# A change to a kernel

A Trainium2 kernel in raw Bass. Each change is traced through the code before it is run; then its result is given, and at the end why.

## The inputs

The reference program's inputs, by name, type and shape:

~~~text
x: float32 [96, 1024]
src: int32 [1632]
dst: int32 [1632]
edge_type_5: int32 [1632]
L0_gnn_edge_type_weights: float32 [4]
L0_gnn_wq: float32 [1024, 1024]
L0_gnn_bq: float32 [1024]
L0_gnn_wk: float32 [1024, 1024]
L0_gnn_bk: float32 [1024]
L0_gnn_wv: float32 [1024, 1024]
L0_gnn_bv: float32 [1024]
L0_gnn_wiq: float32 [1024, 1024]
L0_gnn_biq: float32 [1024]
L0_gnn_wik: float32 [1024, 1024]
L0_gnn_bik: float32 [1024]
L0_gnn_wiv: float32 [1024, 1024]
L0_gnn_biv: float32 [1024]
L0_gnn_wo: float32 [1024, 1024]
L0_gnn_bo: float32 [1024]
L1_gnn_W_self0: float32 [1024, 1024]
L1_gnn_W_neigh0: float32 [1024, 1024]
L1_gnn_b0: float32 [1024]
L1_gnn_W_self1: float32 [1024, 1024]
L1_gnn_W_neigh1: float32 [1024, 1024]
L1_gnn_b1: float32 [1024]
L2_gnn_W: float32 [1024, 1024]
L2_gnn_b: float32 [1024]
L3_gnn_W1: float32 [1024, 256]
L3_gnn_b1: float32 [256]
L3_gnn_W2: float32 [256, 1024]
L3_gnn_b2: float32 [1024]
~~~

## The kernel

This version passes the check below. Parts that the changes do not touch are left out, as marked.

~~~python
import concourse.bass as bass
from concourse import mybir
from contextlib import ExitStack
N, D, F = 96, 1024, 256
P = 128
KC = D // P
H, DH = 16, 64
NE, EC = 1632, 17
HB = D // 2
HC = KC // 2
TW = HC * N
SR, BR = 44, 76
LN_EPS = 1e-5
SCALE = 1.0 / DH ** 0.5
NO_EDGE = -1.0e30
TRI = 32768.0
UNITS, UNIT = 50, 2 * D
RAW, RING = 5, 10
Q, K, V, Q2, K2, V2, O, SAGE0, SAGE1, GCN2, GCN3A, GCN3B = range(12)
FIRST_UNIT = {Q: 0, K: 4, V: 8, Q2: 12, K2: 16, V2: 20, O: 24, SAGE0: 28, SAGE1: 36, GCN2: 44, GCN3A: 48, GCN3B: 49}
CHUNKS = 2 * UNITS
BY_DVE = 1
BEFORE = {i: 2 * u for i, u in FIRST_UNIT.items()}
EVENTS = [("h0T", 2), ("eqA", 2), ("eqB", 2), ("qT", 2), ("voids", 1), ("kT", 2), ("keyA", 2), ("keyB", 2),
          ("counts", 1), ("vT", 2), ("degrees", 1), ("q2T", 2), ("k2T", 2), ("scores0", 2), ("scores1", 2), ("probsT0", 2), ("probsT1", 2),
          ("headsT", 2), ("h1T", 2), ("mean1T", 2), ("rowsum", 1), ("hiddenT", 2), ("mean2T", 2), ("h2T", 2),
          ("h3T", 2), ("gT", 1)]
def bank_fills():
    count, out = [0] * 8, {}
    for t, (name, halves) in enumerate(EVENTS):
        for j in range(halves):
            b = 4 + 2 * (t % 2) + j
            count[b] += 1
            out[name, j] = (b, count[b])
    return out
FILL = bank_fills()
for _i in range(12):
    for _j in range(2):
        FILL[_i, _j] = (2 * (_i % 2) + _j, _i // 2 + 1)
WARM = {"h0T": 10, "eqA": 3, "h1T": 14, "hiddenT": 2, "h2T": 14, "h3T": 14}
PIECES = [(0, 5), (5, 9), (9, 13), (13, 17)]
ACT_HI = ["h0T", "qT", "kT", "vT", "headsT", "h1T", "mean1T", "hiddenT", "mean2T", "h2T", "h3T", "gT"]
HI_COUNT = {}
for _name in ACT_HI:
    for _j in range(1 if _name == "gT" else 2):
        HI_COUNT[_name, _j] = len(HI_COUNT) + 1
def gnn_kernel(nc, x_in, weights, biases, edges, edge_w, out):
    f32, f32r, bf16, i32 = mybir.dt.float32, mybir.dt.float32r, mybir.dt.bfloat16, mybir.dt.int32
    ALU, ACT, AX = mybir.AluOpType, mybir.ActivationFunctionType, mybir.AxisListType
    ctx = ExitStack()
    with ctx:
        def sb(name, shape, dt=f32):
            return ctx.enter_context(nc.sbuf_tensor(name, shape, dt))
        def sem(name):
            return ctx.enter_context(nc.semaphore(name))
        raw = sb("raw", [P, RAW, 2, D])
        w_hi = sb("w_hi", [P, RING, D], f32r)
        w_lo = sb("w_lo", [P, RING, D], f32r)
        x = sb("x", [N, D])
        h = sb("h", [N, D])
        ev = sb("ev", [N, 2, D])
        a_hi = sb("a_hi", [P, 3, KC, N], f32r)
        a_lo = sb("a_lo", [P, 3, KC, N], f32r)
        q2T = sb("q2T", [P, KC, N])
        k2T = sb("k2T", [P, KC, N])
        S = sb("S", [N, EC, N])
        PT = sb("PT", [N, EC, N])
# ... lines 68 to 78 left out
        ident = sb("ident", [N, N])
# ... lines 80 to 100 left out
        C = sb("C", [N, 2, N])
# ... lines 102 to 108 left out
        stats = sb("stats", [N, 2, 6])
# ... lines 110 to 116 left out
        psum = [ctx.enter_context(nc.psum_tensor(f"bank{b}", [P, HB], f32)) for b in range(8)]
# ... lines 118 to 121 left out
        hi_ready = sem("hi_ready")
        first_hi = sem("first_hi")
        ring_free = sem("ring_free")
        full = [sem(f"full{b}") for b in range(8)]
        drained = [sem(f"drained{b}") for b in range(8)]
        act_hi = sem("act_hi")
        centered = sem("centered")
        scaled = sem("scaled")
        eps_ready, var_ready, std_ready = sem("eps_ready"), sem("var_ready"), sem("std_ready")
        cleared, bias_hi, bias_lo = sem("cleared"), sem("bias_hi"), sem("bias_lo")
        warm_ready, sel_f_ready, sel_ready, ident_ready = sem("warm_ready"), sem("sel_f_ready"), sem("sel_ready"), sem("ident_ready")
        diag_ready, tri_ready, live_ready = sem("diag_ready"), sem("tri_ready"), sem("live_ready")
        onehots_ready, keys_ready = sem("onehots_ready"), sem("keys_ready")
        kind_ready, ew_ready, mask_ready = sem("kind_ready"), sem("ew_ready"), sem("mask_ready")
        mdeg_ready, sdeg_ready, dis_ready = sem("mdeg_ready"), sem("sdeg_ready"), sem("dis_ready")
        A1_ready, A23_ready = sem("A1_ready"), sem("A23_ready")
        max_ready, exp_ready, inverse_ready = sem("max_ready"), sem("exp_ready"), sem("inverse_ready")
        probs_ready = sem("probs_ready")
        pool_step, dve_step, act_step = sem("pool_step"), sem("dve_step"), sem("act_step")
        out_ready, stored = sem("out_ready"), sem("stored")
        def tcols(j):
            return slice(j * HC, (j + 1) * HC)
        def hcols(j):
            return slice(j * HB, (j + 1) * HB)
        def tview(b, rows=P, k=HC):
            return psum[b][0:rows, 0:k * N].rearrange("p (c n) -> p c n", n=N)
        block = ctx.enter_context(nc.Block())
        @block.sync
        def _(sp):
            for j in range(2):
                sp.dma_start(x[:, hcols(j)], x_in[:, hcols(j)]).then_inc(x_loaded[j], 16)
            def load(u, r):
                sp.dma_start(raw[:, r, :, :].rearrange("p c n -> p (c n)"), weights[u]).then_inc(raw_loaded[r], 16)
            load(0, 0)
            sp.dma_start(edges_i[:, :, :], edges).then_inc(edges_loaded, 16)
            sp.wait_ge(cleared, 1)
            for p in (0, 32, 64):
                sp.dma_start(b_raw[p:p + 12, :], biases).then_inc(biases_loaded, 16)
            sp.dma_start(ew[:, :], edge_w.to_broadcast([N, 4])).then_inc(ew_loaded, 16)
            for r in range(1, RAW):
                load(r, r)
            with sp.Fori(1, UNITS // RAW) as turn:
                for r in range(RAW):
                    sp.wait_ge(raw_used[r], turn * 2)
                    load(turn * RAW + r, r)
            for j in range(2):
                sp.wait_ge(out_ready, j + 1)
                sp.dma_start(out[:, hcols(j)], x[:, hcols(j)]).then_inc(stored, 16)
            sp.wait_ge(stored, 32)
        @block.gpsimd
        def _(pool):
            steps = [0]
            def step(ins):
                steps[0] += 1
                ins.then_inc(pool_step, 1)
                pool.wait_ge(pool_step, steps[0])
            g = nc.gpsimd
            step(g.memset(ident[:, :], 0.0))
            g.affine_select(out=ident[:, :], in_=ident[:, :], compare_op=ALU.not_equal, fill=1.0, base=0,
                            pattern=[[-1, N]], channel_multiplier=1).then_inc(ident_ready, 1)
            step(g.memset(sel_f, 0.0))
# ... lines 183 to 250 left out
            for k, (cc, AT) in enumerate(((1, A2T), (0, A3T))):
# ... lines 252 to 254 left out
                g.tensor_scalar(AT[:, :], atmp[:, 2 * k + 1, :], dis[:, 1, 2 * N + by:2 * N + by + 1], 0.0,
                                ALU.mult, ALU.add).then_inc(A23_ready, 1)
        @block.scalar
        def _(act):
            a = nc.scalar
            steps, done = [0], [BY_DVE]
            def step(ins):
                steps[0] += 1
                ins.then_inc(act_step, 1)
                act.wait_ge(act_step, steps[0])
            def weights_hi(upto):
                while done[0] < min(upto, CHUNKS):
                    s = done[0]
                    u, c = divmod(s, 2)
                    if c == 0 or s == BY_DVE:
                        act.wait_ge(raw_loaded[u % RAW], 16 * (u // RAW + 1))
                    if s >= RING:
                        act.wait_ge(ring_free, s - RING + 1)
                    a.activation(w_hi[:, s % RING, :], raw[:, u % RAW, c, :], ACT.Copy).then_inc(hi_ready, 1)
                    done[0] += 1
            def wait_full(key):
                b, n = FILL[key]
                act.wait_ge(full[b], n)
                return b
            def copy_out(i, halves=(0, 1), func=ACT.Copy, cols=HB):
                for j in halves:
                    b = wait_full((i, j))
                    a.activation(ev[:, i % 2, j * HB:j * HB + cols], psum[b][0:N, 0:cols], func)\
                        .then_inc(drained[b], 1)
            def acts_hi(name, slot, halves=(0, 1), k=HC):
                for j in halves:
                    b = wait_full((name, j))
                    a.activation(a_hi[:, slot, j * HC:j * HC + k, :], tview(b, k=k), ACT.Copy).then_inc(act_hi, 1)
            def transposed_out(name, j, tile, scale=1.0):
                b = wait_full((name, j))
                a.activation(tile[:, tcols(j), :], tview(b), ACT.Copy, scale=scale).then_inc(drained[b], 1)
            def norm(layer):
                act.wait_ge(var_ready, layer + 1)
                a.activation(std[:, 0:1], mv[:, 1:2], ACT.Sqrt, bias=eps[:, :]).then_inc(std_ready, 1)
            act.wait_ge(eps_ready, 1)
            a.activation(early[:, :], eps[:, :], ACT.Sqrt)
            norm(0)
            act.wait_ge(sel_f_ready, 1)
            a.activation(sel[:, :, :], sel_f, ACT.Copy).then_inc(sel_ready, 1)
            acts_hi("h0T", 0, (0,))
            weights_hi(2)
            acts_hi("h0T", 0, (1,))
            weights_hi(3)
            act.wait_ge(biases_loaded, 48)
            a.activation(b_parts[:, :], b_raw, ACT.Copy).then_inc(bias_hi, 1)
            weights_hi(BEFORE[K] + 2)
            copy_out(Q)
            weights_hi(BEFORE[V] + 1)
            acts_hi("qT", 1)
            weights_hi(BEFORE[V] + 4)
            copy_out(K)
            weights_hi(BEFORE[Q2] + 3)
# ... lines 312 to 314 left out
            weights_hi(BEFORE[Q2] + 7)
            act.wait_ge(ew_loaded, 16)
            step(a.activation(ews[:, 0, :], ew[:, :], ACT.Abs))
            step(a.activation(ews[:, 1, :], ews[:, 0, :], ACT.Exp, scale=-1.0))
            step(a.activation(ews[:, 2, :], ews[:, 1, :], ACT.Ln, bias=1.0))
            weights_hi(BEFORE[K2] + 4)
            acts_hi("vT", 0)
            weights_hi(BEFORE[K2] + 5)
            copy_out(Q2)
            weights_hi(BEFORE[V2] + 4)
            transposed_out("q2T", 0, q2T, SCALE)
            transposed_out("q2T", 1, q2T, SCALE)
            weights_hi(BEFORE[V2] + 7)
            copy_out(K2)
            transposed_out("k2T", 0, k2T)
            weights_hi(BEFORE[V2] + 7)
            for p in range(4):
                b, _ = FILL[f"scores{p // 2}", p % 2]
                act.wait_ge(max_ready, p + 1)
                for c in range(4):
                    hh = 4 * p + c
                    a.activation(S[:, hh, :], psum[b][0:N, c * N:(c + 1) * N], ACT.Exp, bias=nmax[:, hh:hh + 1],
                                 accum_out=rsum[:, 0, hh:hh + 1]).then_inc(exp_ready if c < 3 else drained[b], 1)
                weights_hi(BEFORE[V2] + 8 + 2 * p)
            copy_out(V2, (0,))
            for p in (0, 2):
                b = wait_full((f"probsT{p // 2}", p % 2))
                a.activation(PT[:, 4 * p:4 * p + 4, :], tview(b, N), ACT.Copy).then_inc(drained[b], 1)
            acts_hi("headsT", 1)
            weights_hi(BEFORE[SAGE0] + 3)
            norm(1)
            weights_hi(BEFORE[SAGE0] + 4)
            acts_hi("h1T", 2)
            acts_hi("mean1T", 0)
            b, n = FILL["degrees", 0]
            act.wait_ge(drained[b], n)
            a.activation(dis[:, 0, :], deg[:, :], ACT.Sqrt).then_inc(sdeg_ready, 1)
            weights_hi(BEFORE[SAGE1] + 3)
            copy_out(SAGE0, (0,), ACT.Relu)
            weights_hi(BEFORE[SAGE1] + 3)
            acts_hi("hiddenT", 1)
            acts_hi("mean2T", 2)
            weights_hi(BEFORE[GCN2] + 3)
            norm(2)
            weights_hi(BEFORE[GCN2] + 4)
            acts_hi("h2T", 0)
            weights_hi(BEFORE[GCN3A] + 3)
            norm(3)
            acts_hi("h3T", 1)
            weights_hi(CHUNKS)
            copy_out(GCN3A, (0,), ACT.Relu, F)
            acts_hi("gT", 2, (0,), 2)
        @block.vector
        def _(dve):
            v = nc.vector
            steps, done = [0], [0]
            def step(ins):
                steps[0] += 1
                ins.then_inc(dve_step, 1)
                dve.wait_ge(dve_step, steps[0])
            def weights_lo(upto):
                while done[0] < min(upto, CHUNKS):
                    s = done[0]
                    u, c = divmod(s, 2)
                    if s < BY_DVE:
                        dve.wait_ge(first_hi, s + 1)
                    else:
                        dve.wait_ge(hi_ready, s - BY_DVE + 1)
                    v.tensor_tensor(w_lo[:, s % RING, :], raw[:, u % RAW, c, :], w_hi[:, s % RING, :].bitcast(f32),
                                    ALU.subtract).then_inc(raw_used[u % RAW], 1)
                    done[0] += 1
            def wait_full(key):
                b, n = FILL[key]
                dve.wait_ge(full[b], n)
                return b
            def copy_out(i, j):
                b = wait_full((i, j))
                v.tensor_copy(ev[:, i % 2, hcols(j)], psum[b][0:N, :]).then_inc(drained[b], 1)
            def acts_lo(name, slot, halves=(0, 1), k=HC):
                for j in halves:
                    b, _ = FILL[name, j]
                    dve.wait_ge(act_hi, HI_COUNT[name, j])
                    v.tensor_tensor(a_lo[:, slot, j * HC:j * HC + k, :], tview(b, k=k),
                                    a_hi[:, slot, j * HC:j * HC + k, :].bitcast(f32), ALU.subtract)\
                        .then_inc(drained[b], 1)
            def transposed_out(name, j, tile):
                b = wait_full((name, j))
                v.tensor_copy(tile[:, tcols(j), :], tview(b)).then_inc(drained[b], 1)
            def residual(i):
                for j in range(2):
                    b = wait_full((i, j))
                    v.tensor_tensor(x[:, hcols(j)], psum[b][0:N, :], x[:, hcols(j)], ALU.add).then_inc(drained[b], 1)
                    dve.wait_ge(drained[b], FILL[i, j][1])
                    ins = v.bn_stats(stats[:, j, :], x[:, hcols(j)])
                    if j == 1:
                        step(ins)
                    else:
                        ins.then_inc(dve_step, 1)
                        steps[0] += 1
            def norm(layer, matrices):
                v.bn_aggr(mv[:, :], stats[:, :, :].rearrange("p a b -> p (a b)")).then_inc(var_ready, 1)
                dve.wait_ge(var_ready, layer + 1)
                v.tensor_scalar(h[:, hcols(0)], x[:, hcols(0)], mv[:, 0:1], 0.0, ALU.subtract, ALU.max)\
                    .then_inc(centered, 1)
                dve.wait_ge(std_ready, layer + 1)
                step(v.reciprocal(std[:, 1:2], std[:, 0:1]))
                for n, M in enumerate(matrices):
                    v.tensor_scalar(scaled_m[:, n, :], M[:, :], std[:, 1:2], None, ALU.mult).then_inc(scaled, 1)
                    if n == 0:
                        v.tensor_scalar(h[:, hcols(1)], x[:, hcols(1)], mv[:, 0:1], 0.0, ALU.subtract, ALU.max)\
                            .then_inc(centered, 1)
            v.memset(eps[:, :], LN_EPS).then_inc(eps_ready, 1)
            v.memset(warm[:, :], 0.0).then_inc(warm_ready, 1)
            v.memset(b_raw, 0.0).then_inc(cleared, 1)
            step(v.memset(rs[:, :].bitcast(f32), 0.0))
            for j in range(2):
                dve.wait_ge(x_loaded[j], 16)
                step(v.bn_stats(stats[:, j, :], x[:, hcols(j)]))
            dve.wait_ge(ident_ready, 1)
            norm(0, (ident,))
            dve.wait_ge(raw_loaded[0], 16)
            for s in range(BY_DVE):
                v.tensor_copy(w_hi[:, s, :], raw[:, 0, s, :]).then_inc(first_hi, 1)
            weights_lo(1)
            acts_lo("h0T", 0, (0,))
            weights_lo(2)
            acts_lo("h0T", 0, (1,))
            weights_lo(BEFORE[K] + 4)
            def mark_same(name, p):
                c0, c1 = PIECES[p]
                b = wait_full((name, p % 2))
                v.tensor_tensor(same[:, c0:c1, :], tview(b, N, c1 - c0),
                                pair[:, c0:c1].unsqueeze(2).to_broadcast([N, c1 - c0, N]), ALU.is_equal)\
                    .then_inc(drained[b], 1)
            dve.wait_ge(diag_ready, 1)
            mark_same("eqA", 0)
            mark_same("eqA", 1)
# ... lines 452 to 457 left out
            b = wait_full(("voids", 0))
            v.tensor_scalar(live[:, :], psum[b][0:N, 0:EC], 0.0, None, ALU.is_equal).then_inc(drained[b], 1)
            dve.wait_ge(drained[b], FILL["voids", 0][1])
            v.tensor_tensor(live[:, :], live[:, :], key[:, :], ALU.mult).then_inc(live_ready, 1)
            weights_lo(BEFORE[Q2] + 2)
            acts_lo("kT", 2)
            def last_keys(name, p):
                c0, c1 = PIECES[p]
                b = wait_full((name, p % 2))
                v.tensor_reduce(out=kmax[:, p, :], in_=tview(b, N, c1 - c0).rearrange("p c d -> p d c"), axis=AX.X,
                                op=ALU.max).then_inc(drained[b], 1)
            weights_lo(BEFORE[Q2] + 4)
            last_keys("keyA", 0)
# ... lines 471 to 474 left out
            for p in range(4):
                b, n = FILL[("keyA", "keyB")[p // 2], p % 2]
                dve.wait_ge(drained[b], n)
            step(v.tensor_tensor(kmax[:, 0:2, :], kmax[:, 0:2, :], kmax[:, 2:4, :], ALU.max))
            step(v.tensor_tensor(kmax[:, 0, :], kmax[:, 0, :], kmax[:, 1, :], ALU.max))
            step(v.tensor_copy(kind_i[:, 0, :], kmax[:, 0, :]))
            step(v.tensor_scalar(kind_i[:, 1, :], kind_i[:, 0, :], 7, None, ALU.bitwise_and))
            v.tensor_copy(kind[:, :], kind_i[:, 1, :]).then_inc(kind_ready, 1)
            dve.wait_ge(act_step, 3)
            v.scalar_tensor_tensor(ews[:, 3, :], ew[:, :], 0.0, ews[:, 2, :], ALU.max, ALU.add).then_inc(ew_ready, 1)
            weights_lo(BEFORE[Q2] + 7)
            b = wait_full(("counts", 0))
            v.tensor_copy(C[:, :, :], tview(b, N, 2)).then_inc(drained[b], 1)
            weights_lo(BEFORE[K2] + 2)
            acts_lo("vT", 0)
# ... lines 490 to 492 left out
            v.reciprocal(mdeg[:, 1, :], mdeg[:, 0, :]).then_inc(mdeg_ready, 1)
            v.tensor_scalar(deg[:, :], psum[b][0:N, 0:2 * N + 2], 1.0, None, ALU.add).then_inc(drained[b], 1)
            weights_lo(BEFORE[V2] + 5)
            transposed_out("k2T", 1, k2T)
            weights_lo(BEFORE[V2] + 6)
            def sums_inverted(p):
                heads = slice(4 * p, 4 * p + 4)
                dve.wait_ge(exp_ready, 3 * p + 3)
                b, n = FILL[f"scores{p // 2}", p % 2]
                dve.wait_ge(drained[b], n)
                v.reciprocal(rsum[:, 1, heads], rsum[:, 0, heads]).then_inc(inverse_ready, 1)
            for p in range(4):
                b = wait_full((f"scores{p // 2}", p % 2))
                v.tensor_reduce(out=nmax[:, 4 * p:4 * p + 4], in_=tview(b, N), axis=AX.X, op=ALU.max, negate=True)\
                    .then_inc(max_ready, 1)
                if p >= 1:
                    weights_lo(BEFORE[V2] + 6 + p)
                    sums_inverted(p - 1)
            weights_lo(BEFORE[V2] + 10)
            sums_inverted(3)
            weights_lo(BEFORE[O] + 3)
            copy_out(V2, 1)
            for p in (1, 3):
                b = wait_full((f"probsT{p // 2}", p % 2))
                v.tensor_copy(PT[:, 4 * p:4 * p + 4, :], tview(b, N)).then_inc(drained[b], 1)
            acts_lo("headsT", 1)
            weights_lo(BEFORE[SAGE0] + 2)
            residual(O)
            dve.wait_ge(A1_ready, 1)
            norm(1, (ident, A1T))
            weights_lo(BEFORE[SAGE0] + 4)
            acts_lo("h1T", 2)
            acts_lo("mean1T", 0)
            dve.wait_ge(sdeg_ready, 1)
            v.reciprocal(dis[:, 1, :], dis[:, 0, :]).then_inc(dis_ready, 1)
            weights_lo(BEFORE[SAGE0] + 8)
            b = wait_full(("rowsum", 0))
            for p in (0, 32):
                step(v.tensor_copy(rs[p:p + 12, :], psum[b][0:12, 0:N]))
            v.tensor_tensor(rs[64:76, :], psum[b][0:12, 0:N], rs[0:12, :].bitcast(f32), ALU.subtract)\
                .then_inc(drained[b], 1)
            weights_lo(BEFORE[SAGE1] + 2)
            b = wait_full((SAGE0, 1))
            v.tensor_scalar(ev[:, SAGE0 % 2, hcols(1)], psum[b][0:N, :], 0.0, None, ALU.max).then_inc(drained[b], 1)
            weights_lo(BEFORE[SAGE1] + 3)
            acts_lo("hiddenT", 1)
            acts_lo("mean2T", 2)
            weights_lo(BEFORE[GCN2] + 2)
            residual(SAGE1)
            dve.wait_ge(A23_ready, 2)
            norm(2, (A2T,))
            weights_lo(BEFORE[GCN2] + 4)
            acts_lo("h2T", 0)
            weights_lo(BEFORE[GCN3A] + 2)
            residual(GCN2)
            norm(3, (A3T,))
            weights_lo(BEFORE[GCN3A] + 3)
            acts_lo("h3T", 1)
            weights_lo(CHUNKS)
            acts_lo("gT", 2, (0,), 2)
            for j in range(2):
                b = wait_full((GCN3B, j))
                v.tensor_tensor(x[:, hcols(j)], psum[b][0:N, :], x[:, hcols(j)], ALU.add).then_inc(out_ready, 1)
        @block.tensor
        def _(pe):
            t = nc.tensor
            owed = [False]
            def refill(key):
                b, n = FILL[key]
                if n > 1:
                    pe.wait_ge(drained[b], n - 1)
                return b
            def wait_drained(key):
                b, n = FILL[key]
                pe.wait_ge(drained[b], n)
            def bias(i, opens=True):
                halves, cols = (1, F) if i == GCN3A else (2, HB)
                for j in range(halves):
                    b = refill((i, j))
                    if i == GCN2:
                        if j == 0:
                            wait_drained(("rowsum", 0))
                        lhs, rows = rs[:, :], BR
                    else:
                        lhs, rows = sel[:, i, :], SR
                    ins = t.matmul(psum[b][0:N, 0:cols], lhs, b_parts[0:rows, j * HB:j * HB + cols], start=opens,
                                   stop=False)
                    if owed[0]:
                        ins.then_inc(ring_free, 1)
                        owed[0] = False
            def keep_warm(name, count=None):
                b = refill((name, 0))
                for _ in range(count or WARM[name]):
                    t.matmul(psum[b][0:N, :], warm[:, 0:N], warm[:, :], start=True, stop=True)
            def wait_high(key):
                pe.wait_ge(act_hi, HI_COUNT[key])
            def product(i, slot, ready, first=0, last=True, begin=0, end=KC, opens=False):
                g0 = 2 * (FIRST_UNIT[i] + first)
                banks = [FILL[i, j][0] for j in range(2)]
                def term(k, n, j, start=False, stop=False):
                    lhs, rhs = ((a_hi, w_hi), (a_hi, w_lo), (a_lo, w_hi))[n]
                    return t.matmul(psum[banks[j]][0:N, :], lhs[:, slot, k, :], rhs[:, (g0 + k) % RING, hcols(j)],
                                    start=start, stop=stop)
                k = begin
                while k < end:
                    if k % HC == 0 and k > 0:
                        wait_drained((ready, k // HC))
                    if k == 0:
                        wait_high((ready, 0))
                        for kk in (0, 1):
                            wait_split(g0 + kk)
                            for n in (0, 1):
                                for j in range(2):
                                    term(kk, n, j, start=opens and kk == n == 0)
                        wait_drained((ready, 0))
                        for kk in (0, 1):
                            for j in range(2):
                                ins = term(kk, 2, j)
                            ins.then_inc(ring_free, 1)
                        k += 2
                    elif last and k == KC - 2:
                        for kk in (k, k + 1):
                            wait_split(g0 + kk)
                        for j in range(2):
                            for kk in (k, k + 1):
                                for n in range(3):
                                    ins = term(kk, n, j, stop=(kk == KC - 1 and n == 2))
                                if kk == k and j == 1:
                                    ins.then_inc(ring_free, 1)
                            ins.then_inc(full[banks[j]], 1)
                        owed[0] = True
                        k += 2
                    else:
                        wait_split(g0 + k)
                        for n in range(3):
                            for j in range(2):
                                ins = term(k, n, j)
                        ins.then_inc(ring_free, 1)
                        k += 1
            def wait_split(g):
                u, c = divmod(g, 2)
                pe.wait_ge(raw_used[u % RAW], 2 * (u // RAW) + c + 1)
            def transpose(name, tile, j):
                b = refill((name, j))
                for c in range(HC):
                    k = j * HC + c
                    ins = t.transpose(psum[b][:, c * N:(c + 1) * N], tile[:, k * P:(k + 1) * P], ident[:, :])
                ins.then_inc(full[b], 1)
            def aggregate(name, tile, AT, halves=2, k=HC, layer=None):
                for j in range(halves):
                    if layer is not None:
                        pe.wait_ge(centered, 2 * layer + j + 1)
                    b = refill((name, j))
                    for c in range(k):
                        kk = j * HC + c
                        ins = t.matmul(psum[b][:, c * N:(c + 1) * N], tile[:, kk * P:(kk + 1) * P], AT, start=True,
                                       stop=True)
                    ins.then_inc(full[b], 1)
            def transpose_result(name, i):
                for j in range(2):
                    wait_drained((i, j))
                    transpose(name, ev[:, i % 2, :], j)
            def compare_pairs(name, p):
                c0, c1 = PIECES[p]
                b = refill((name, p % 2))
                o = psum[b][0:N, 0:(c1 - c0) * N]
                t.matmul(o, ones[:, :], diag[:, c0:c1, :].rearrange("p c n -> p (c n)"), start=True, stop=False)
                t.matmul(o.rearrange("p (c n) -> p c n", n=N), ident_b[:, :],
                         tri_b[:, :].unsqueeze(1).to_broadcast([N, c1 - c0, N]), start=False, stop=True)\
                    .then_inc(full[b], 1)
            def pair_keys(name, p):
                c0, c1 = PIECES[p]
                b = refill((name, p % 2))
                for c in range(c0, c1):
                    ins = t.matmul(psum[b][0:N, (c - c0) * N:(c - c0 + 1) * N], oh_src[:, c, :], oh_key[:, c, :],
                                   start=True, stop=True)
                ins.then_inc(full[b], 1)
            pe.wait_ge(warm_ready, 1)
            keep_warm("h0T")
            pe.wait_ge(scaled, 1)
            aggregate("h0T", h, scaled_m[:, 0, :], layer=0)
            keep_warm("eqA")
            product(Q, 0, "h0T", end=2, last=False, opens=True)
            keep_warm("eqA", 1)
            product(Q, 0, "h0T", begin=2, end=6, last=False)
            pe.wait_ge(sel_ready, 1)
            pe.wait_ge(bias_lo, 1)
            bias(Q, opens=False)
            product(Q, 0, "h0T", begin=6)
            pe.wait_ge(ident_ready, 1)
            bias(K)
            product(K, 0, "h0T", end=2, last=False)
            pe.wait_ge(diag_ready, 1)
            pe.wait_ge(tri_ready, 1)
            for p in (0, 1):
                compare_pairs("eqA", p)
# ... lines 689 to 706 left out
            product(Q2, 1, "qT", end=2, last=False)
            pe.wait_ge(onehots_ready, 2 * EC)
            pe.wait_ge(keys_ready, 1)
            for p in (0, 1):
                pair_keys("keyA", p)
# ... lines 712 to 734 left out
            product(K2, 2, "kT", begin=6)
            bias(V2)
            product(V2, 0, "vT", end=2, last=False)
            transpose_result("k2T", K2)
            product(V2, 0, "vT", begin=2, end=3, last=False)
            pe.wait_ge(mask_ready, 1)
            for e in range(2):
                wait_drained(("q2T", e))
                wait_drained(("k2T", e))
                for j in range(2):
                    b = refill((f"scores{e}", j))
                    t.matmul(tview(b, N), ident[:, :], mask[:, :].unsqueeze(1).to_broadcast([N, HC, N]),
                             start=True, stop=False)
                    for c in range(HC):
                        rows, kk = slice(DH * j, DH * j + DH), HC * e + c
                        ins = t.matmul(psum[b][0:N, c * N:(c + 1) * N], q2T[rows, kk, :], k2T[rows, kk, :],
                                       start=False, stop=(c == HC - 1))
                    ins.then_inc(full[b], 1)
            product(V2, 0, "vT", begin=3)
            bias(O)
            for p in range(4):
                name = f"probsT{p // 2}"
                pe.wait_ge(probs_ready, p + 1)
                b = refill((name, p % 2))
                for c in range(4):
                    ins = t.transpose(psum[b][0:N, c * N:(c + 1) * N], S[:, 4 * p + c, :], ident[:, :])
                ins.then_inc(full[b], 1)
            for e in range(2):
                wait_drained((V2, e))
                for j in range(2):
                    wait_drained((f"probsT{e}", j))
                b = refill(("headsT", e))
                for c in range(HC):
                    for j in range(2):
                        head = 2 * (HC * e + c) + j
                        ins = t.matmul(psum[b][DH * j:DH * j + DH, c * N:(c + 1) * N],
                                       ev[:, V2 % 2, head * DH:(head + 1) * DH], PT[:, 8 * e + 4 * j + c, :],
                                       start=True, stop=True)
                ins.then_inc(full[b], 1)
            product(O, 1, "headsT")
            bias(SAGE0)
            keep_warm("h1T")
            pe.wait_ge(scaled, 2)
            aggregate("h1T", h, scaled_m[:, 0, :], layer=1)
            pe.wait_ge(scaled, 3)
            aggregate("mean1T", h, scaled_m[:, 1, :])
            product(SAGE0, 2, "h1T", last=False, end=4)
            pe.wait_ge(A23_ready, 1)
            b = refill(("rowsum", 0))
            t.matmul(psum[b][0:12, 0:N], bcol[:, :], A2T[:, :], start=True, stop=True).then_inc(full[b], 1)
            product(SAGE0, 2, "h1T", last=False, begin=4)
            product(SAGE0, 0, "mean1T", first=4)
            bias(SAGE1)
            keep_warm("hiddenT")
            transpose_result("hiddenT", SAGE0)
            aggregate("mean2T", ev[:, SAGE0 % 2, :], A1T[:, :])
            product(SAGE1, 1, "hiddenT", last=False)
            product(SAGE1, 2, "mean2T", first=4)
            bias(GCN2)
            keep_warm("h2T")
            pe.wait_ge(scaled, 4)
            aggregate("h2T", h, scaled_m[:, 0, :], layer=2)
            product(GCN2, 0, "h2T")
            bias(GCN3A)
            keep_warm("h3T")
            pe.wait_ge(scaled, 5)
            aggregate("h3T", h, scaled_m[:, 0, :], layer=3)
            b = FILL[GCN3A, 0][0]
            for k in range(KC):
                g = 2 * FIRST_UNIT[GCN3A] + k // 4
                if k % HC == 0:
                    wait_drained(("h3T", k // HC))
                    wait_split(g)
                r, c = g % RING, slice((k % 4) * F, (k % 4 + 1) * F)
                for n, (lhs, rhs) in enumerate(((a_hi, w_hi), (a_hi, w_lo), (a_lo, w_hi))):
                    ins = t.matmul(psum[b][0:N, 0:F], lhs[:, 1, k, :], rhs[:, r, c], start=False,
                                   stop=(k == KC - 1 and n == 2))
            ins.then_inc(full[b], 1)
            bias(GCN3B)
            wait_drained((GCN3A, 0))
            aggregate("gT", ev[:, GCN3A % 2, :], A3T[:, :], 1, 2)
            wait_drained(("gT", 0))
            for k in range(2):
                wait_split(2 * FIRST_UNIT[GCN3B] + k)
            for j in range(2):
                b = FILL[GCN3B, j][0]
                for k in range(2):
                    r = (2 * FIRST_UNIT[GCN3B] + k) % RING
                    for n, (lhs, rhs) in enumerate(((a_hi, w_hi), (a_hi, w_lo), (a_lo, w_hi))):
                        ins = t.matmul(psum[b][0:N, :], lhs[:, 2, k, :], rhs[:, r, hcols(j)], start=False,
                                       stop=(k == 1 and n == 2))
                ins.then_inc(full[b], 1)
WEIGHTS = [("L0_gnn_wq", True), ("L0_gnn_wk", True), ("L0_gnn_wv", True), ("L0_gnn_wiq", True), ("L0_gnn_wik", True),
           ("L0_gnn_wiv", True), ("L0_gnn_wo", True), ("L1_gnn_W_self0", False), ("L1_gnn_W_neigh0", False),
           ("L1_gnn_W_self1", False), ("L1_gnn_W_neigh1", False), ("L2_gnn_W", True), ("L3_gnn_W1", False),
           ("L3_gnn_W2", False)]
BIASES = ["L0_gnn_bq", "L0_gnn_bk", "L0_gnn_bv", "L0_gnn_biq", "L0_gnn_bik", "L0_gnn_biv", "L0_gnn_bo", "L1_gnn_b0",
          "L1_gnn_b1", "L2_gnn_b", "L3_gnn_b1", "L3_gnn_b2"]
def kernel(**inputs):
# ... lines 834 to 837 left out
    for name, transposed in WEIGHTS:
        w = np.asarray(inputs[name])
        w = w.T if transposed else w
        rows, cols = w.shape
        per = UNIT // cols
# ... lines 843 to 854 left out
    args = [nc.dram_tensor(f"in_{k}", a.shape, mybir.dt.from_np(a.dtype), kind="ExternalInput").ap()
            for k, a in arrays.items()]
    args.append(nc.dram_tensor("out_x", (N, D), mybir.dt.float32, kind="ExternalOutput").ap())
# ... lines 858 to 861 left out
~~~

## The check

Each version is built for the chip and then run in the instruction-level simulator with its race detector on. The run must end, and the outputs must be finite and agree with the reference within bounds. A version can fail by a data race, a semaphore race, a deadlock, NaN or inf, wrong values, a read of memory that it has not written, or a refusal by the build. The simulator fills memory that was never written with NaN and refuses most reads of bytes that still belong to an earlier tile.

## Change 1, to the kernel above

~~~diff
--- before.py
+++ after.py
@@ -37,7 +37,7 @@
 for _i in range(12):
     for _j in range(2):
         FILL[_i, _j] = (2 * (_i % 2) + _j, _i // 2 + 1)
-WARM = {"h0T": 10, "eqA": 3, "h1T": 14, "hiddenT": 2, "h2T": 14, "h3T": 14}
+WARM = {"h0T": 10, "eqA": 3, "hiddenT": 2}
 PIECES = [(0, 5), (5, 9), (9, 13), (13, 17)]
 ACT_HI = ["h0T", "qT", "kT", "vT", "headsT", "h1T", "mean1T", "hiddenT", "mean2T", "h2T", "h3T", "gT"]
 HI_COUNT = {}
@@ -138,7 +138,8 @@
         max_ready, exp_ready, inverse_ready = sem("max_ready"), sem("exp_ready"), sem("inverse_ready")
         probs_ready = sem("probs_ready")
         pool_step, dve_step, act_step = sem("pool_step"), sem("dve_step"), sem("act_step")
-        out_ready, stored = sem("out_ready"), sem("stored")
+        left_ready, right_ready, stored = sem("left_ready"), sem("right_ready"), sem("stored")
+        x_kept = sem("x_kept")
         def tcols(j):
             return slice(j * HC, (j + 1) * HC)
         def hcols(j):
@@ -165,7 +166,8 @@
                     sp.wait_ge(raw_used[r], turn * 2)
                     load(turn * RAW + r, r)
             for j in range(2):
-                sp.wait_ge(out_ready, j + 1)
+                sp.wait_ge(left_ready, j + 1)
+                sp.wait_ge(right_ready, j + 1)
                 sp.dma_start(out[:, hcols(j)], x[:, hcols(j)]).then_inc(stored, 16)
             sp.wait_ge(stored, 32)
         @block.gpsimd
@@ -288,7 +290,10 @@
             def transposed_out(name, j, tile, scale=1.0):
                 b = wait_full((name, j))
                 a.activation(tile[:, tcols(j), :], tview(b), ACT.Copy, scale=scale).then_inc(drained[b], 1)
-            def norm(layer):
+            def norm(layer, i=None):
+                for j in range(2 if layer > 0 else 0):
+                    b = wait_full((i, j))
+                    a.activation(x[:, hcols(j)], psum[b][0:N, :], ACT.Copy).then_inc(x_kept, 1)
                 act.wait_ge(var_ready, layer + 1)
                 a.activation(std[:, 0:1], mv[:, 1:2], ACT.Sqrt, bias=eps[:, :]).then_inc(std_ready, 1)
             act.wait_ge(eps_ready, 1)
@@ -342,7 +347,7 @@
                 a.activation(PT[:, 4 * p:4 * p + 4, :], tview(b, N), ACT.Copy).then_inc(drained[b], 1)
             acts_hi("headsT", 1)
             weights_hi(BEFORE[SAGE0] + 3)
-            norm(1)
+            norm(1, O)
             weights_hi(BEFORE[SAGE0] + 4)
             acts_hi("h1T", 2)
             acts_hi("mean1T", 0)
@@ -355,15 +360,18 @@
             acts_hi("hiddenT", 1)
             acts_hi("mean2T", 2)
             weights_hi(BEFORE[GCN2] + 3)
-            norm(2)
+            norm(2, SAGE1)
             weights_hi(BEFORE[GCN2] + 4)
             acts_hi("h2T", 0)
             weights_hi(BEFORE[GCN3A] + 3)
-            norm(3)
+            norm(3, GCN2)
             acts_hi("h3T", 1)
             weights_hi(CHUNKS)
             copy_out(GCN3A, (0,), ACT.Relu, F)
             acts_hi("gT", 2, (0,), 2)
+            for j in range(2):
+                b = wait_full((GCN3B, j))
+                a.activation(x[:, j * HB:j * HB + HB // 2], psum[b][0:N, 0:HB // 2], ACT.Copy).then_inc(left_ready, 1)
         @block.vector
         def _(dve):
             v = nc.vector
@@ -400,20 +408,18 @@
             def transposed_out(name, j, tile):
                 b = wait_full((name, j))
                 v.tensor_copy(tile[:, tcols(j), :], tview(b)).then_inc(drained[b], 1)
-            def residual(i):
+            def statistics(i):
                 for j in range(2):
                     b = wait_full((i, j))
-                    v.tensor_tensor(x[:, hcols(j)], psum[b][0:N, :], x[:, hcols(j)], ALU.add).then_inc(drained[b], 1)
-                    dve.wait_ge(drained[b], FILL[i, j][1])
-                    ins = v.bn_stats(stats[:, j, :], x[:, hcols(j)])
-                    if j == 1:
-                        step(ins)
-                    else:
-                        ins.then_inc(dve_step, 1)
-                        steps[0] += 1
+                    v.bn_stats(stats[:, j, :], psum[b][0:N, :]).then_inc(drained[b], 1)
+                for j in range(2):
+                    b, n = FILL[i, j]
+                    dve.wait_ge(drained[b], n)
             def norm(layer, matrices):
                 v.bn_aggr(mv[:, :], stats[:, :, :].rearrange("p a b -> p (a b)")).then_inc(var_ready, 1)
                 dve.wait_ge(var_ready, layer + 1)
+                if layer > 0:
+                    dve.wait_ge(x_kept, 2 * layer)
                 v.tensor_scalar(h[:, hcols(0)], x[:, hcols(0)], mv[:, 0:1], 0.0, ALU.subtract, ALU.max)\
                     .then_inc(centered, 1)
                 dve.wait_ge(std_ready, layer + 1)
@@ -517,7 +523,7 @@
                 v.tensor_copy(PT[:, 4 * p:4 * p + 4, :], tview(b, N)).then_inc(drained[b], 1)
             acts_lo("headsT", 1)
             weights_lo(BEFORE[SAGE0] + 2)
-            residual(O)
+            statistics(O)
             dve.wait_ge(A1_ready, 1)
             norm(1, (ident, A1T))
             weights_lo(BEFORE[SAGE0] + 4)
@@ -538,13 +544,13 @@
             acts_lo("hiddenT", 1)
             acts_lo("mean2T", 2)
             weights_lo(BEFORE[GCN2] + 2)
-            residual(SAGE1)
+            statistics(SAGE1)
             dve.wait_ge(A23_ready, 2)
             norm(2, (A2T,))
             weights_lo(BEFORE[GCN2] + 4)
             acts_lo("h2T", 0)
             weights_lo(BEFORE[GCN3A] + 2)
-            residual(GCN2)
+            statistics(GCN2)
             norm(3, (A3T,))
             weights_lo(BEFORE[GCN3A] + 3)
             acts_lo("h3T", 1)
@@ -552,7 +558,7 @@
             acts_lo("gT", 2, (0,), 2)
             for j in range(2):
                 b = wait_full((GCN3B, j))
-                v.tensor_tensor(x[:, hcols(j)], psum[b][0:N, :], x[:, hcols(j)], ALU.add).then_inc(out_ready, 1)
+                v.tensor_copy(x[:, j * HB + HB // 2:(j + 1) * HB], psum[b][0:N, HB // 2:]).then_inc(right_ready, 1)
         @block.tensor
         def _(pe):
             t = nc.tensor
@@ -580,6 +586,12 @@
                     if owed[0]:
                         ins.then_inc(ring_free, 1)
                         owed[0] = False
+            def residual(i, layer, opens):
+                for j in range(2):
+                    b = refill((i, j))
+                    if layer > 0:
+                        pe.wait_ge(x_kept, 2 * layer - 1 + j)
+                    t.matmul(psum[b][0:N, :], ident[:, :], x[:, hcols(j)], start=opens, stop=False)
             def keep_warm(name, count=None):
                 b = refill((name, 0))
                 for _ in range(count or WARM[name]):
@@ -752,6 +764,7 @@
                     ins.then_inc(full[b], 1)
             product(V2, 0, "vT", begin=3)
             bias(O)
+            residual(O, 0, opens=False)
             for p in range(4):
                 name = f"probsT{p // 2}"
                 pe.wait_ge(probs_ready, p + 1)
@@ -773,7 +786,7 @@
                 ins.then_inc(full[b], 1)
             product(O, 1, "headsT")
             bias(SAGE0)
-            keep_warm("h1T")
+            residual(SAGE1, 1, opens=True)
             pe.wait_ge(scaled, 2)
             aggregate("h1T", h, scaled_m[:, 0, :], layer=1)
             pe.wait_ge(scaled, 3)
@@ -784,19 +797,19 @@
             t.matmul(psum[b][0:12, 0:N], bcol[:, :], A2T[:, :], start=True, stop=True).then_inc(full[b], 1)
             product(SAGE0, 2, "h1T", last=False, begin=4)
             product(SAGE0, 0, "mean1T", first=4)
-            bias(SAGE1)
+            bias(SAGE1, opens=False)
             keep_warm("hiddenT")
             transpose_result("hiddenT", SAGE0)
             aggregate("mean2T", ev[:, SAGE0 % 2, :], A1T[:, :])
             product(SAGE1, 1, "hiddenT", last=False)
             product(SAGE1, 2, "mean2T", first=4)
             bias(GCN2)
-            keep_warm("h2T")
+            residual(GCN2, 2, opens=False)
             pe.wait_ge(scaled, 4)
             aggregate("h2T", h, scaled_m[:, 0, :], layer=2)
             product(GCN2, 0, "h2T")
             bias(GCN3A)
-            keep_warm("h3T")
+            residual(GCN3B, 3, opens=True)
             pe.wait_ge(scaled, 5)
             aggregate("h3T", h, scaled_m[:, 0, :], layer=3)
             b = FILL[GCN3A, 0][0]
@@ -810,7 +823,7 @@
                     ins = t.matmul(psum[b][0:N, 0:F], lhs[:, 1, k, :], rhs[:, r, c], start=False,
                                    stop=(k == KC - 1 and n == 2))
             ins.then_inc(full[b], 1)
-            bias(GCN3B)
+            bias(GCN3B, opens=False)
             wait_drained((GCN3A, 0))
             aggregate("gT", ev[:, GCN3A % 2, :], A3T[:, :], 1, 2)
             wait_drained(("gT", 0))
~~~

### Trace

1. Hunks in order.
 - `WARM` loses h1T, h2T and h3T.
 - Semaphore `out_ready` becomes `left_ready`, `right_ready`, and `x_kept` is added.
 - SP waits on both ready semaphores before each output DMA.
 - ACT `norm(layer, i)` copies PSUM banks of `i` into `x` for layers 1 to 3 and increments `x_kept`; the calls pass O, SAGE1, GCN2.
 - ACT ends with copies of the left 256 columns of each GCN3B bank into `x`.
 - DVE `residual` becomes `statistics`: `bn_stats` straight from PSUM, incrementing `drained`.
 - DVE `norm` waits `x_kept >= 2 * layer`.
 - DVE ends with copies of the right 256 columns.
 - PE gains `residual(i, layer, opens)`, a matmul of `ident` by `x`; it is called for O, SAGE1, GCN2 and GCN3B. Three `keep_warm` calls go, and two `bias` calls get `opens=False`.

2. Banks. `FILL[i, j] = (2*(i%2)+j, i//2+1)`. O=6: banks 0,1, n=4. SAGE0=7: banks 2,3, n=4. SAGE1=8: banks 0,1, n=5. GCN2=9: banks 2,3, n=5. GCN3A=10: bank 0, n=6. GCN3B=11: banks 2,3, n=6.

3. Do accumulation groups keep their sums? For O, `bias(O)` opens with start=True over 512 columns and `residual(O, 0, opens=False)` adds. GCN2 has the same order. For SAGE1, `residual(SAGE1, 1, opens=True)` opens banks 0,1 over 512 columns and 96 partitions, then `bias(SAGE1, opens=False)` adds, then the products run with `start=False`. Between them PE writes banks 2,3 (SAGE0) and banks 4 to 7 (h1T, mean1T, rowsum). The Trainium skill's PSUM page confines a first matmul's clearing to its own bank and quadrants, so nothing clears banks 0,1 in between. GCN3B opens banks 2,3 after `bias(GCN3A)` on bank 0; GCN3A's products use bank 0, h3T and gT use banks 4 to 6. Each sum has exactly one opener.

4. Is each value counted once? Previously x += psum; now psum contains x plus the layer result, and `x` is overwritten by the copy. The final copies are plain copies of psum, and GCN3B had x added by `residual(GCN3B, 3, ...)`. The arithmetic agrees. `ident` and `x` are fp32, the same kind of operands as `ident` by `mask` in the scores; output is 512 fp32, one bank. K is 96 on both operands. Legal and precise.

5. Who writes `x` and `ident` before PE's first read? PE waits `ident_ready` before `bias(K)`. For layer 0, `x` comes by DMA; DVE waits `x_loaded[j]` for both halves before `norm(0)`, and PE waits `centered` 1 and 2 in `aggregate("h0T", ..., layer=0)`. That orders the reads of `residual(O, 0)`.

6. Can ACT overwrite `x` while PE still reads it? `norm(1, O)` waits `full[b]` at 4, incremented by the last product matmul of O, issued after the residual matmul. The tensor engine page says matmuls complete in program order, so the read is over. DVE's earlier reads of `x` in `norm(0)` incremented `centered`, which PE awaited before the product chain. For SAGE1 the same: `residual(SAGE1, 1)` precedes `full` 5, and DVE's `norm(1)` reads precede `centered` 3,4, awaited in h1T. GCN2 and GCN3B repeat it. Closed.

7. `drained` for O, SAGE1 and GCN2 is now incremented by DVE's `bn_stats` alone, though ACT also reads the bank. Can PE refill under ACT's copy? Banks 0,1 after O: the next writer is `residual(SAGE1, 1)`, with `refill` (drained >= 4) and `pe.wait_ge(x_kept, 2 * layer - 1 + j)`, values 1 and 2, which are ACT's two O copies. After SAGE1, the next writer of bank 0 is `bias(GCN3A)`; it waits drained >= 5, and PE has passed `residual(GCN2, 2)` with x_kept 3 and 4. After GCN2, banks 2,3 are next written by `residual(GCN3B, 3)`, x_kept 5 and 6. Every refill is covered by both readers.

8. Semaphore counts. `x_kept` has one incrementer, ACT, two per layer: 2, 4, 6. DVE waits 2, 4, 6. `left_ready` only ACT, `right_ready` only DVE, each waited at 1 then 2. `drained` keeps one increment per fill of O, SAGE1 and GCN2. `dve_step`: the removed `residual` bumped both counter and semaphore, and later `step` calls count from the Python `steps[0]`, which no longer includes them; printed waits stay consistent. Lines 183 to 250 of Pool are left out, so a Pool wait on `dve_step` cannot be seen.

9. Deadlock? PE at `residual(SAGE1, 1)` waits for ACT's O copy, whose only need is `full` from `product(O)`, already issued. ACT reaches it after `weights_hi(59)`; last chunk 58 needs ring_free 49, which product O's first freed chunk gives. `norm(2)` follows `weights_hi(91)`: chunk 90 needs 81, and SAGE1's chunks reach 87. `norm(3)` follows `weights_hi(99)`: chunk 98 needs 89, given early in GCN2. ACT then waits `var_ready`, which DVE raises before its own `x_kept` wait. No cycle. The `owed` increments are taken by `bias(SAGE0)`, `bias(SAGE1)`, `bias(GCN2)` and `bias(GCN3A)` as before.

10. Do the removed `keep_warm` calls take a needed wait along? Each held only `refill((name, 0))`; `aggregate` performs the same `refill` for each half. They wrote scratch, and the aggregate's start=True overwrites every column that is read. Only the clock state changes.

11. DVE statistics: `bn_stats` reads one fp32 PSUM tensor of 512 columns per half, the length it had in SBUF. `statistics` then waits both `drained` values (4 for O) before `bn_aggr` reads `stats`, so the same-engine read is fenced. The previous `bn_aggr` finished under `var_ready`. `h` is computed from `x` after `x_kept`. Closed.

12. Do ACT and DVE now read one bank together? Yes: after `full`, ACT's `activation(x[:, hcols(j)], psum[b]...)` and DVE's `bn_stats(..., psum[b]...)` have no order, and at the end ACT reads columns 0 to 255 and DVE 256 to 511 of the same GCN3B bank. The PSUM page states that on silicon even two reads of one bank and quadrant collide and may return wrong data. In the printed earlier code, ACT and DVE reads of one bank are chained (`act_hi`, `max_ready`) or split by bank. So a hazard on the chip is real. Whether the check's detector reports two unordered reads is not shown; no bytes are both read and written without order, since the `x` column ranges of the final writes are disjoint.

13. Output DMA: half j of `x` is columns j*512 to j*512+511; ACT writes the first 256, DVE the last 256, and SP waits both at j+1. Complete.

14. Weighing: values, groups, counts and refills all hold. The riskiest new access is PE's refill of a bank that ACT is still copying, closed by `pe.wait_ge(x_kept, 2 * layer - 1 + j)`. The one open fault is the unordered pair of reads of one PSUM bank, which would come first at O as a bank conflict if the detector counts reads against reads. A pass is the forecast, with that conflict as the main alternative.

Verdict before the run: it passes the check (chance of passing: 66 in 100).

### Result

The version failed with a data race.

~~~text
PsumBankConflict: PSUM bank conflict (core 0): Activation READ(bank0) and the earlier DVE READ(bank0) both use PSUM bank 0, partitions 0-31, and nothing orders them: the earlier instruction is DVE instruction #113 and engine Activation is only synchronized with DVE instructions through #110.
Prior Instruction I-879 : DVE BNStats wait:S[full0]>=4 out=[dt.float32@stats_set:[[12, 96], [1, 6]]] in=[dt.float32@bank0_set:[[512, 96], [1, 512]]]  update:S[drained0]++1
Current Instruction I-492 : ACT Activation wait:S[full0]>=4 out=[dt.float32@x_set:[[1024, 96], [1, 512]]] in=[dt.float32@bank0_set:[[512, 96], [1, 512]], 0, 1, 0] func=ActivationFunctionType.Copy  update:S[x_kept]++1
~~~

## Trying a fix

Step 12 found it. The message's DVE #113 (`BNStats`, `full0>=4`, updates `drained0`) and Activation `Copy` (`full0>=4`, updates `x_kept`) both read bank0; Activation is synchronized only through #110. ACT must wait for the `bn_stats` increment, and for `right_ready` in the GCN3B tail, which has the same slip.

~~~diff
--- before.py
+++ after.py
@@ -294,4 +294,5 @@
                 for j in range(2 if layer > 0 else 0):
                     b = wait_full((i, j))
+                    act.wait_ge(drained[b], FILL[i, j][1])
                     a.activation(x[:, hcols(j)], psum[b][0:N, :], ACT.Copy).then_inc(x_kept, 1)
                 act.wait_ge(var_ready, layer + 1)
@@ -372,4 +373,5 @@
             for j in range(2):
                 b = wait_full((GCN3B, j))
+                act.wait_ge(right_ready, j + 1)
                 a.activation(x[:, j * HB:j * HB + HB // 2], psum[b][0:N, 0:HB // 2], ACT.Copy).then_inc(left_ready, 1)
         @block.vector
~~~

Each ACT read now follows the DVE read of its bank, while `x_kept` still holds PE's refill behind ACT. No count changes. The new risk is a cycle: DVE reaches `statistics` after chunks 58, 90 and 98, and ACT has already split 59, 91 and 99, so none appears. The tail's DVE copies need nothing from ACT's tail. A second fault hidden behind the first, perhaps in left-out lines, is the remaining doubt. Chance of passing: 87 in 100.

The patched version passed the check.

The run confirms the two waits together; the tail's wait was not tested alone, and nothing was run on a chip. The patch cures the fault and keeps the change, but gives up the overlap of the two readers on each bank. "ACT must wait" is too strong: a DVE wait on `x_kept` before `bn_stats` would also order the first pair. In the tail, SP's wait on `right_ready` is now implied by `left_ready`.

## Why change 1 failed

The rule that decides is in the Trainium skill's PSUM page: two engines on one bank and quadrant need an order, read against read included. Before the change, `residual` and the closing GCN3B additions read these banks on DVE alone.

A run on a chip could go wrong too: the page measured ScalarE-read with VectorE-read raising `PSUM_COLLISION` on 20 of 20 executes where the streams overlap, with wrong data mostly returned.

The trace in hindsight. Step 12 found the exact pair, then let it go with "Whether the check's detector reports two unordered reads is not shown", and fell back on whether any byte is both read and written. That is the wrong test for PSUM, where the page that the step cited counts reads against reads.

Step 14 then ranked a fault visible in the code below a pass, and named as riskiest the refill that step 7 had already closed. The printed code settled the missing order beforehand: both helpers call `wait_full((i, j))` on the same key, and before its copy ACT waits on nothing that follows DVE's `bn_stats`. The first pair is at O, as step 14 said.

The second place in step 12, the split GCN3B banks, stays split in the patched version, with ACT's half ordered after DVE's. The recounted ring figures of step 9 (49, 81, 89) and the fill numbers of steps 2 and 7 hold.

To carry over. When a change makes a second engine read a PSUM bank after the same `full` event, look for a wait that orders the two reads. Disjoint columns or read-only access does not excuse the pair on one bank and quadrant.
